# Attention softmax denominators moved to their own PSUM bank with column-tiled matmuls, packed V, a deeper probability ring and partial tile sums on VectorE

A Trainium2 kernel in raw Bass for eight cores, reviewed for correctness before it was run.

## The reference

~~~python
import numpy as np
import jax
import jax.numpy as jnp
def _softmax(x, axis=-1):
    return jax.nn.softmax(x, axis=axis)
def _gelu(x):
    return jax.nn.gelu(x, approximate=True)
def _silu(x):
    return jax.nn.silu(x)
def _sigmoid(x):
    return jax.nn.sigmoid(x)
def _layernorm(x, axis=-1, eps=1e-5):
    m = jnp.mean(x, axis=axis, keepdims=True)
    v = jnp.var(x, axis=axis, keepdims=True)
    return (x - m) / jnp.sqrt(v + eps)
def _scatter_add(tgt, idx, src, axis=0):
    return tgt.at[idx].add(src)
def _segment_sum(src, seg, n):
    return jax.ops.segment_sum(src, seg, n)
kernel_name = 'mk_recurrent_d1_jaxref_1024_2796e7'
def setup_inputs(seed: int = 0):
    np.random.seed(seed)
    _w = jnp.asarray
    def _L0_attn_setup():
        import jax, jax.numpy as jnp
        import numpy as np
        PALACE_N = 64
        PALACE_BLOCK = 8
        def _palace_base():
            pid = jnp.arange(PALACE_N) // PALACE_BLOCK
            intra = pid[:, None] == pid[None, :]
            return jnp.where(intra, 1.0, 0.5).astype(jnp.float32)
        def _get_mask(T, inter_palace_weight):
            base = _palace_base()
            ii = jnp.arange(T) % PALACE_N
            base_T = base[ii[:, None], ii[None, :]]
            intra = (base_T == 1.0).astype(jnp.float32)
            inter = (base_T < 1.0).astype(jnp.float32)
            return intra + jax.nn.sigmoid(inter_palace_weight) * inter
        key = jax.random.key(seed)
        ks = jax.random.split(key, 5)
        B, T, D = (4, 2048, 1024)
        x = jax.random.normal(ks[0], (B, T, D), dtype=jnp.float32)
        s = 1.0 / np.sqrt(D)
        Wq = jax.random.normal(ks[1], (D, D), dtype=jnp.float32) * s
        Wk = jax.random.normal(ks[2], (D, D), dtype=jnp.float32) * s
        Wv = jax.random.normal(ks[3], (D, D), dtype=jnp.float32) * s
        inter_palace_weight = jnp.float32(0.1)
        return {'x': x, 'Wq': Wq, 'Wk': Wk, 'Wv': Wv, 'inter_palace_weight': inter_palace_weight}
    _L0_attn_in = _L0_attn_setup()
    def _L0_ffn_setup():
        import jax, jax.numpy as jnp
        import numpy as np
        EPS = 1e-05
        def _quantize(W):
            gamma = jnp.mean(jnp.abs(W))
            return jnp.clip(jnp.round(W / (gamma + EPS)), -1.0, 1.0)
        key = jax.random.key(seed)
        k_x, k_w1, k_b1, k_w2, k_b2 = jax.random.split(key, 5)
        n_embd = 1024
        d_ff = 4 * n_embd
        B, S = (4, 4096)
        bound1 = 1.0 / np.sqrt(n_embd)
        bound2 = 1.0 / np.sqrt(d_ff)
        x = jax.random.normal(k_x, (B, S, n_embd), dtype=jnp.float32)
        W1 = jax.random.uniform(k_w1, (d_ff, n_embd), jnp.float32, -bound1, bound1)
        b1 = jax.random.uniform(k_b1, (d_ff,), jnp.float32, -bound1, bound1)
        W2 = jax.random.uniform(k_w2, (n_embd, d_ff), jnp.float32, -bound2, bound2)
        b2 = jax.random.uniform(k_b2, (n_embd,), jnp.float32, -bound2, bound2)
        return {'x': x, 'W1': W1, 'b1': b1, 'W2': W2, 'b2': b2}
    _L0_ffn_in = _L0_ffn_setup()
    _d = {
        "L0_attn_x": _L0_attn_in["x"],
        "L0_attn_Wq": _L0_attn_in["Wq"],
        "L0_attn_Wk": _L0_attn_in["Wk"],
        "L0_attn_Wv": _L0_attn_in["Wv"],
        "L0_attn_inter_palace_weight": _L0_attn_in["inter_palace_weight"],
        "L0_ffn_W1": _L0_ffn_in["W1"],
        "L0_ffn_b1": _L0_ffn_in["b1"],
        "L0_ffn_W2": _L0_ffn_in["W2"],
        "L0_ffn_b2": _L0_ffn_in["b2"],
    }
    _x0 = _d["L0_attn_x"]
    _d["L0_attn_x"] = jax.random.normal(jax.random.fold_in(jax.random.key(seed), 1), (8, 2048, 1024), dtype=_x0.dtype)
    del _x0
    return _d
def reference(L0_attn_x, L0_attn_Wq, L0_attn_Wk, L0_attn_Wv, L0_attn_inter_palace_weight, L0_ffn_W1, L0_ffn_b1, L0_ffn_W2, L0_ffn_b2):
    def _L0_attn_ref(x, Wq, Wk, Wv, inter_palace_weight):
        import jax, jax.numpy as jnp
        import numpy as np
        PALACE_N = 64
        PALACE_BLOCK = 8
        def _palace_base():
            pid = jnp.arange(PALACE_N) // PALACE_BLOCK
            intra = pid[:, None] == pid[None, :]
            return jnp.where(intra, 1.0, 0.5).astype(jnp.float32)
        def _get_mask(T, inter_palace_weight):
            base = _palace_base()
            ii = jnp.arange(T) % PALACE_N
            base_T = base[ii[:, None], ii[None, :]]
            intra = (base_T == 1.0).astype(jnp.float32)
            inter = (base_T < 1.0).astype(jnp.float32)
            return intra + jax.nn.sigmoid(inter_palace_weight) * inter
        B, T, D = x.shape
        H = 16
        hd = D // H
        scale = hd ** (-0.5)
        pmask = _get_mask(T, inter_palace_weight)
        q = (x @ Wq.T).reshape(B, T, H, hd)
        k = (x @ Wk.T).reshape(B, T, H, hd)
        v = (x @ Wv.T).reshape(B, T, H, hd)
        attn = jnp.einsum('bqhd,bkhd->bhqk', q, k) * scale
        attn = attn * pmask[None, None, :, :]
        attn = jax.nn.softmax(attn, axis=-1)
        attn = jnp.nan_to_num(attn, nan=0.0)
        out = jnp.einsum('bhqk,bkhd->bqhd', attn, v)
        return out.reshape(B, T, D)
    def _L0_ffn_ref(x, W1, b1, W2, b2):
        import jax, jax.numpy as jnp
        import numpy as np
        EPS = 1e-05
        def _quantize(W):
            gamma = jnp.mean(jnp.abs(W))
            return jnp.clip(jnp.round(W / (gamma + EPS)), -1.0, 1.0)
        Wq1 = _quantize(W1)
        Wq2 = _quantize(W2)
        h = jax.nn.relu(jnp.einsum('bsd,fd->bsf', x, Wq1) + b1)
        out = jnp.einsum('bsf,df->bsd', h, Wq2) + b2
        return out
    x = L0_attn_x
    xn = _layernorm(x, axis=-1)
    s = _L0_attn_ref(xn, L0_attn_Wq, L0_attn_Wk, L0_attn_Wv, L0_attn_inter_palace_weight)
    g = _silu(_L0_ffn_ref(xn, L0_ffn_W1, L0_ffn_b1, L0_ffn_W2, L0_ffn_b2))
    x = x + s * g
    return x
~~~

## The kernel before

This version passed the check below.

~~~python
import contextlib
import numpy as np
import concourse.bass as bass
import concourse.mybir as mybir
from concourse.bass_utils import run_bass_kernel_spmd
F32 = mybir.dt.float32
BF16 = mybir.dt.bfloat16
AF = mybir.ActivationFunctionType
ALU = mybir.AluOpType
AX = mybir.AxisListType
T, D, F = 2048, 1024, 4096
H, HD = 16, 64
HP = H // 2
DC = D // 128
KC = T // 128
TS = T // 512
NQ = 4
FCQ = F // NQ // 128
NITP = HP * TS
NGR = NITP * KC // 2
NGAM = F * D // (128 * 2048)
ARENA = 206816
XR = 4
PR = 4
QR = 4
SR = 3
GR = 3
ER = 8
PRE = [("K", 0, 0), ("Q", 0), ("K", 0, 1), ("K", 0, 2), ("K", 0, 3)]
FFN = []
for _q in range(NQ):
    FFN += [("F1", _q, fc, ts) for fc in range(FCQ) for ts in range(TS)]
    FFN += [("F2", _q, dc, ts) for dc in range(DC) for ts in range(TS)]
F_OF = {u: i for i, u in enumerate(FFN)}
THR_SLOT = (30, 58)
FFN_FROM = 32
def build_slots():
    slot = [None] * NGR
    for i in range(1, NITP):
        slot[8 * i - 3] = ("Q", i)
    for hp in range(1, HP):
        for ts, back in enumerate((16, 13, 10, 7)):
            slot[32 * hp - back] = ("K", hp, ts)
    for k in range(2):
        assert slot[THR_SLOT[k]] is None
        slot[THR_SLOT[k]] = ("THR", k)
    free = [g for g in range(NGR) if slot[g] is None]
    vs = [("V", tc) for tc in range(KC)]
    fs = list(FFN)
    for g in free:
        if vs:
            slot[g] = vs.pop(0)
        elif g >= FFN_FROM:
            slot[g] = fs.pop(0)
    return slot, fs
SLOT, TAIL = build_slots()
UNITS = PRE + [u for u in SLOT if u is not None] + TAIL
NPRE = len(PRE)
NATT = len(UNITS) - len(TAIL)
U_OF = {u: i for i, u in enumerate(UNITS)}
LASTF2 = [("F2", NQ - 1, dc, ts) for dc in range(DC) for ts in range(TS)]
BANK = [6 + i % 2 if i < NATT else (i - NATT) % 8 for i in range(len(UNITS))]
ON_ACT = {u for u in TAIL if u[0] == "F1"} | set(LASTF2)
EV_AT = {}
_n = [0, 0]
for _u in UNITS:
    _n[_u in ON_ACT] += 1
    EV_AT[_u] = _n[_u in ON_ACT]
GAM_AT = {}
for _i in range(NGAM):
    GAM_AT.setdefault(4 + (3 * _i) // 2, []).append(_i)
for _i in range(NGAM):
    GAM_AT.setdefault(29 + (7 * _i) // 4, []).append(NGAM + _i)
THR_EV = {THR_SLOT[0] + 1: 0, THR_SLOT[1] + 1: 1}
NQZ = len(FFN) // 4
def quant_after(f):
    return f // 4 + 2 if f % 4 == 1 and f // 4 + 2 < NQZ else None
STAGE = []
for _g in range(NGR + 1):
    STAGE += [("gam", i) for i in GAM_AT.get(_g, [])]
    if THR_EV.get(_g) == 0:
        STAGE += [("qz", 0), ("qz", 1)]
    if _g >= 1 and SLOT[_g - 1] in F_OF:
        if quant_after(F_OF[SLOT[_g - 1]]) is not None:
            STAGE.append(("qz", quant_after(F_OF[SLOT[_g - 1]])))
for _u in TAIL:
    if quant_after(F_OF[_u]) is not None:
        STAGE.append(("qz", quant_after(F_OF[_u])))
assert len(STAGE) == 2 * NGAM + NQZ
def perm_for(t):
    pid = (np.arange(t) % 64) // 8
    return np.argsort(pid, kind="stable")
def build_nc():
    nc = bass.Bass("TRN2", target_bir_lowering=False)
    xP = nc.dram_tensor("xP", [T, D], F32, kind="ExternalInput").ap()
    xT = nc.dram_tensor("xT", [D, T], F32, kind="ExternalInput").ap()
    wqd = nc.dram_tensor("wqb", [HP * 128, DC * 128], F32, kind="ExternalInput").ap()
    wkd = nc.dram_tensor("wkb", [HP * 128, DC * 128], F32, kind="ExternalInput").ap()
    wvd = nc.dram_tensor("wvb", [2 * 128, DC * 512], F32, kind="ExternalInput").ap()
    w1d = nc.dram_tensor("w1b", [F, D], F32, kind="ExternalInput").ap()
    w2d = nc.dram_tensor("w2b", [F, D], F32, kind="ExternalInput").ap()
    b1d = nc.dram_tensor("b1r", [128, F // 128], F32, kind="ExternalInput").ap()
    b2d = nc.dram_tensor("b2r", [128, DC], F32, kind="ExternalInput").ap()
    ipwd = nc.dram_tensor("ipw", [128, 1], F32, kind="ExternalInput").ap()
    idd = nc.dram_tensor("ident", [128, 128], BF16, kind="ExternalInput").ap()
    outT = nc.dram_tensor("outT", [D, T], F32, kind="ExternalOutput").ap()
    arena = nc.alloc_sbuf_tensor("arena", [128, ARENA], mybir.dt.uint8).ap()
    def at(off, cols, dtype):
        return arena[0:128, off:off + cols * (2 if dtype == BF16 else 4)].bitcast(dtype)
    vt = at(2 * T, HP * KC * 192, BF16)
    s_of = [at(0 if p == 0 else 2 * T + 2 * KC * 192 * (p - 1), T, BF16) for p in range(HP)]
    o = 2 * T + 2 * HP * KC * 192
    o_xn = o
    xn = at(o, DC * T, BF16)
    o += 2 * DC * T
    o_att = o
    qb = [at(o + 2048 * i, 1024, BF16) for i in range(2)]
    o += 4096
    kb = [at(o + 2 * T * i, T, BF16) for i in range(2)]
    o += 4 * T
    pt = [at(o + 2048 * i, 1024, BF16) for i in range(PR)]
    o += 2048 * PR
    wq = at(o, 1024, BF16)
    wk = at(o + 2048, 1024, BF16)
    o += 4096
    un = [at(o + 1024 * i, 512, BF16) for i in range(2)]
    lnd = at(o + 2048, 512, F32)
    rcp = at(o + 4096, 512, BF16)
    o += 5120
    xr = [at(o_xn + 2048 * i, 512, F32) for i in range(ER)]
    ot = [at(o_att + 2048 * i, 512, F32) for i in range(ER)]
    cb = at(o_att + 2048 * ER, 512, F32)
    gb = [at(o_att + 2048 * ER + 2048 + 1024 * i, 512, BF16) for i in range(2)]
    assert o_att + 2048 * ER + 4096 <= o
    o_y = o
    y = at(o, DC * T, BF16)
    o += 2 * DC * T
    o_h = o
    h = at(o, FCQ * T, BF16)
    o += 2 * FCQ * T
    gam = [at(o_y + 8192 * i, 2048, F32) for i in range(GR)]
    wv = [at(o_h + 20480, DC * 512, BF16), at(o_y + 8192 * GR, DC * 512, BF16)]
    xs = [at(o_h + 4096 * i, 1024, F32) for i in range(XR)]
    xh = [at(o_h + 16384 + 2048 * i, 1024, BF16) for i in range(2)]
    stg = [at(o + 4096 * i, 1024, F32) for i in range(SR)]
    o += 4096 * SR
    wz = [at(o + 2048 * i, 1024, BF16) for i in range(QR)]
    o += 2048 * QR
    lt = at(o, 1024, BF16)
    o += 2048
    ident = at(o, 128, BF16)
    o += 256
    b1r = at(o, F // 128, F32)
    o += 128
    b2r = at(o, DC, F32)
    o += 32
    gred = at(o, 2 * NGAM, F32)
    o += 128
    gsum = [at(o + 32 * i, 1, F32) for i in range(2)]
    thr = [at(o + 64 + 32 * i, 1, F32) for i in range(2)]
    thrn = [at(o + 128 + 32 * i, 1, F32) for i in range(2)]
    o += 192
    onesf = at(o, 128, F32)
    o += 512
    ipwt, sge, sgp, sig, epsT = [at(o + 32 * i, 1, F32) for i in range(5)]
    o += 160
    bst = [at(o + 64 * i, 12, F32) for i in range(2)]
    o += 128
    bmv = [at(o + 32 * i, 2, F32) for i in range(2)]
    lnv = [at(o + 64 + 32 * i, 1, F32) for i in range(2)]
    rsd = [at(o + 128 + 32 * i, 1, F32) for i in range(2)]
    o += 192
    biasm4 = at(o, 1, F32)
    o += 32
    assert o <= ARENA, o
    PS = nc.alloc_psum_tensor("PS", [128, 4096], F32).ap()
    PSh = PS.bitcast(BF16)
    def bank(i):
        return PS[:, 512 * i:512 * (i + 1)]
    def v_a(hp, kc):
        return vt[:, 192 * (hp * KC + kc):192 * (hp * KC + kc) + 128]
    def v_b(hp, kc):
        return vt[:, 192 * (hp * KC + kc) + 64:192 * (hp * KC + kc) + 192]
    def v_heads(half, kc):
        return vt.rearrange("p (h k a c) -> p h k a c", h=HP, k=KC, a=3)[:, 4 * half:4 * half + 4, kc, 0:3:2, :]
    es = contextlib.ExitStack()
    def sem(name):
        return es.enter_context(nc.semaphore(name))
    d_id, d_b1, d_b2, d_ipw = sem("d_id"), sem("d_b1"), sem("d_b2"), sem("d_ipw")
    d_x = [sem(f"d_x{i}") for i in range(XR)]
    d_wv = [sem(f"d_wv{i}") for i in range(2)]
    d_wq, d_wk = sem("d_wq"), sem("d_wk")
    d_gam = [sem(f"d_gam{i}") for i in range(GR)]
    d_stg = [sem(f"d_stg{i}") for i in range(SR)]
    d_xr = [sem(f"d_xr{i}") for i in range(ER)]
    d_out = [sem(f"d_out{i}") for i in range(ER)]
    p_tr, p_v, p_u, p_s, p_pv = sem("p_tr"), sem("p_v"), sem("p_u"), sem("p_s"), sem("p_pv")
    a_sg, a_lnv, a_rs, a_xn, a_v = sem("a_sg"), sem("a_lnv"), sem("a_rs"), sem("a_xn"), sem("a_v")
    a_exp, a_ln, a_rc, a_u = sem("a_exp"), sem("a_ln"), sem("a_rc"), sem("a_u")
    v_c, v_sg, v_st, v_mv, v_xh = sem("v_c"), sem("v_sg"), sem("v_st"), sem("v_mv"), sem("v_xh")
    v_u, v_n, v_s = sem("v_u"), sem("v_n"), sem("v_s")
    v_gam, v_gs, v_thr, v_lt, v_qz = sem("v_gam"), sem("v_gs"), sem("v_thr"), sem("v_lt"), sem("v_qz")
    v_cb, v_o = sem("v_cb"), sem("v_o")
    def wait_out_of_psum(e, units):
        on_v = [EV_AT[u] for u in units if u not in ON_ACT]
        on_a = [EV_AT[u] for u in units if u in ON_ACT]
        if on_v:
            e.wait_ge(v_u, max(on_v))
        if on_a:
            e.wait_ge(a_u, max(on_a))
    def sync_program(e):
        e.dma_start(out=xs[0][:], in_=xP[0:128, :]).then_inc(d_x[0], 16)
        e.dma_start(out=ident[:], in_=idd[:]).then_inc(d_id, 16)
        e.dma_start(out=ipwt[:], in_=ipwd[:]).then_inc(d_ipw, 16)
        e.dma_start(out=b1r[:], in_=b1d[:]).then_inc(d_b1, 16)
        e.dma_start(out=b2r[:], in_=b2d[:]).then_inc(d_b2, 16)
        for tc in range(1, KC):
            if tc >= XR:
                e.wait_ge(v_xh, tc - XR + 1)
            e.dma_start(out=xs[tc % XR][:], in_=xP[tc * 128:(tc + 1) * 128, :]).then_inc(d_x[tc % XR], 16)
        for kind, i in STAGE:
            if kind == "gam":
                src = (w1d if i < NGAM else w2d)[256 * (i % NGAM):256 * (i % NGAM + 1), :]
                if i >= GR:
                    e.wait_ge(v_gam, i - GR + 1)
                e.dma_start(out=gam[i % GR][:], in_=src.rearrange("(b p) n -> p b n", p=128)
                            ).then_inc(d_gam[i % GR], 16)
            else:
                qi, j = i // 16, i % 16
                row = (qi * 8 + j % 8) * 128
                if i >= SR:
                    e.wait_ge(v_qz, i - SR + 1)
                e.dma_start(out=stg[i % SR][:], in_=(w1d if j < 8 else w2d)[row:row + 128, :]
                            ).then_inc(d_stg[i % SR], 16)
    def gpsimd_program(e):
        e.dma_start(out=wv[0][:], in_=wvd[0:128, :]).then_inc(d_wv[0], 16)
        e.dma_start(out=wk[:], in_=wkd[0:128, :]).then_inc(d_wk, 16)
        e.dma_start(out=wq[:], in_=wqd[0:128, :]).then_inc(d_wq, 16)
        e.wait_ge(v_xh, KC - 4)
        e.dma_start(out=wv[1][:], in_=wvd[128:256, :]).then_inc(d_wv[1], 16)
        for hp in range(1, HP):
            e.wait_ge(p_u, U_OF[("K", hp - 1, TS - 1)] + 1)
            e.dma_start(out=wk[:], in_=wkd[hp * 128:(hp + 1) * 128, :]).then_inc(d_wk, 16)
            e.wait_ge(p_u, U_OF[("Q", hp * TS - 1)] + 1)
            e.dma_start(out=wq[:], in_=wqd[hp * 128:(hp + 1) * 128, :]).then_inc(d_wq, 16)
        e.wait_ge(v_s, NITP)
        e.wait_ge(p_u, U_OF[("F1", NQ - 1, FCQ - 1, TS - 1)] + 1)
        for i in range(len(LASTF2) + ER):
            if i >= ER:
                n = i - ER
                dc, ts = LASTF2[n][2], LASTF2[n][3]
                e.wait_ge(v_o, n + 1)
                e.dma_start(out=outT[dc * 128:(dc + 1) * 128, ts * 512:(ts + 1) * 512],
                            in_=ot[n % ER][:]).then_inc(d_out[n % ER], 16)
            if i < len(LASTF2):
                dc, ts = LASTF2[i][2], LASTF2[i][3]
                e.dma_start(out=xr[i % ER][:], in_=xT[dc * 128:(dc + 1) * 128, ts * 512:(ts + 1) * 512]
                            ).then_inc(d_xr[i % ER], 16)
        for i in range(ER):
            e.wait_ge(d_out[i], 16 * (len(LASTF2) // ER))
    def tensor_program(e):
        def unit(u):
            i = U_OF[u]
            out = bank(BANK[i])
            before = [j for j in range(i) if BANK[j] == BANK[i]]
            if before:
                wait_out_of_psum(e, [UNITS[before[-1]]])
            if u[0] == "K":
                hp, ts = u[1], u[2]
                if ts == 0:
                    e.wait_ge(d_wk, 16 * (hp + 1))
                for c in range(DC):
                    mm = e.matmul(out, wk[:, c * 128:(c + 1) * 128],
                                  xn[:, c * T + ts * 512:c * T + (ts + 1) * 512],
                                  start=(c == 0), stop=(c == DC - 1))
            elif u[0] == "Q":
                hp, ts = u[1] // TS, u[1] % TS
                if ts == 0:
                    e.wait_ge(d_wq, 16 * (hp + 1))
                for c in range(DC):
                    mm = e.matmul(out, wq[:, c * 128:(c + 1) * 128],
                                  xn[:, c * T + ts * 512:c * T + (ts + 1) * 512],
                                  start=(c == 0), stop=(c == DC - 1))
            elif u[0] == "V":
                tc = u[1]
                if tc == 0:
                    e.wait_ge(d_wv[1], 16)
                for c in range(DC):
                    mm = e.matmul(out, xn[:, c * T + tc * 128:c * T + (tc + 1) * 128],
                                  wv[1][:, c * 512:(c + 1) * 512],
                                  start=(c == 0), stop=(c == DC - 1))
            elif u[0] == "THR":
                e.wait_ge(v_gs, u[1] + 1)
                mm = e.matmul(out[:, 0:1], onesf[:], gsum[u[1]][:], start=True, stop=True)
            elif u[0] == "F1":
                n = F_OF[u] // 4
                ts = u[3]
                if ts == 0:
                    e.wait_ge(v_qz, n + 1)
                for c in range(DC):
                    mm = e.matmul(out, wz[n % QR][:, c * 128:(c + 1) * 128],
                                  xn[:, c * T + ts * 512:c * T + (ts + 1) * 512],
                                  start=(c == 0), stop=(c == DC - 1))
            else:
                n = F_OF[u] // 4
                qi, dc, ts = u[1], u[2], u[3]
                last = qi == NQ - 1
                if ts == 0:
                    e.wait_ge(v_qz, n + 1)
                if dc == 0:
                    wait_out_of_psum(e, [("F1", qi, fc, ts) for fc in range(FCQ)])
                if last:
                    wait_out_of_psum(e, [("F2", qi - 1, dc, ts)])
                    e.matmul(out, ident[:], y[:, dc * T + ts * 512:dc * T + (ts + 1) * 512],
                             start=True, stop=False)
                for c in range(FCQ):
                    mm = e.matmul(out, wz[n % QR][:, c * 128:(c + 1) * 128],
                                  h[:, c * T + ts * 512:c * T + (ts + 1) * 512],
                                  start=(c == 0 and not last), stop=(c == FCQ - 1))
            mm.then_inc(p_u, 1)
        def transposes(tc):
            e.wait_ge(v_xh, tc + 1)
            if tc >= 2:
                e.wait_ge(a_xn, tc - 1)
            for c in range(DC):
                mm = e.transpose(PSh[:, 1024 * (tc % 2) + 128 * c:1024 * (tc % 2) + 128 * (c + 1)],
                                 xh[tc % 2][:, c * 128:(c + 1) * 128], ident[:])
            mm.then_inc(p_tr, 1)
        def v_first(tc):
            e.wait_ge(a_xn, tc + 1)
            if tc >= 2:
                e.wait_ge(a_v, tc - 1)
            for c in range(DC):
                mm = e.matmul(bank(2 + tc % 2), xn[:, c * T + tc * 128:c * T + (tc + 1) * 128],
                              wv[0][:, c * 512:(c + 1) * 512], start=(c == 0), stop=(c == DC - 1))
            mm.then_inc(p_v, 1)
        e.wait_ge(d_id, 16)
        for tc in range(KC):
            transposes(tc)
            if tc == 1:
                e.wait_ge(d_wv[0], 16)
            if tc >= 1:
                v_first(tc - 1)
            if tc >= 4 and tc % 4 == 0:
                unit(("K", 0, tc // 4 - 1))
                if tc == 4:
                    unit(("Q", 0))
        v_first(KC - 1)
        unit(("K", 0, TS - 1))
        def scores(g):
            itp, j = g // 8, g % 8
            hp, qs = itp // TS, itp % TS
            if g == 0:
                e.wait_ge(a_xn, KC)
                e.wait_ge(a_v, KC)
            if j == 0:
                wait_out_of_psum(e, [("Q", itp)])
            if j % 2 == 0 and qs == 0:
                wait_out_of_psum(e, [("K", hp, j // 2)])
            q0, q1 = 256, 768
            step = None
            if j // 2 == qs:
                q0, step = (0, 512) if j % 2 == 0 else (256, 512)
            for kc in (2 * j, 2 * j + 1):
                gi = itp * KC + kc
                b = 2 * (kc % 2)
                if gi >= 2:
                    e.wait_ge(a_exp, gi - 1)
                for hh in range(2):
                    rows = slice(64 * hh, 64 * hh + 64)
                    if step is None:
                        rhs = qb[itp % 2][rows, q0:q1]
                    else:
                        rhs = qb[itp % 2].rearrange("p (b s c) -> p b s c", b=2, s=2)[rows, :, q0 // 256, :]
                    mm = e.matmul(bank(b + hh), kb[hp % 2][rows, kc * 128:(kc + 1) * 128], rhs,
                                  start=True, stop=True, tile_position=(64 * hh, 0))
                mm.then_inc(p_s, 1)
        def pv(g):
            itp, j = g // 8, g % 8
            hp = itp // TS
            if j == 0 and itp >= 1:
                e.wait_ge(v_n, 2 * itp)
                e.wait_ge(a_ln, 2 * itp)
            if g == HP // 2 * TS * 8:
                wait_out_of_psum(e, [("V", tc) for tc in range(KC)])
            for kc in (2 * j, 2 * j + 1):
                gi = itp * KC + kc
                e.wait_ge(a_exp, gi + 1)
                e.matmul(bank(4), v_a(hp, kc), pt[gi % PR][:, 0:512], start=(kc == 0), stop=(kc == KC - 1))
                e.matmul(bank(5), v_b(hp, kc), pt[gi % PR][:, 512:1024], start=(kc == 0),
                         stop=(kc == KC - 1)).then_inc(p_pv, 1)
        e.wait_ge(v_c, 4)
        for g in range(NGR):
            scores(g)
            if g >= 1:
                pv(g - 1)
            if SLOT[g] is not None:
                unit(SLOT[g])
        pv(NGR - 1)
        for n, u in enumerate(TAIL):
            if n == 0:
                e.wait_ge(a_exp, NITP * KC)
            if n == 4:
                e.wait_ge(v_n, 2 * NITP)
                e.wait_ge(a_ln, 2 * NITP)
            unit(u)
    def scalar_program(e):
        e.wait_ge(d_ipw, 16)
        e.activation(out=sge[:], in_=ipwt[:], func=AF.Exp, scale=-1.0).then_inc(a_sg, 1)
        def to_xn(tc):
            e.wait_ge(p_tr, tc + 1)
            e.activation(out=xn.rearrange("p (c t) -> p c t", c=DC)[:, :, tc * 128:(tc + 1) * 128],
                         in_=PSh[:, 1024 * (tc % 2):1024 * (tc % 2 + 1)].rearrange("p (c t) -> p c t", c=DC),
                         func=AF.Copy).then_inc(a_xn, 1)
        def to_vt(tc):
            e.wait_ge(p_v, tc + 1)
            e.activation(out=v_heads(0, tc), in_=bank(2 + tc % 2).rearrange("p (h a c) -> p h a c", h=4, a=2),
                         func=AF.Copy).then_inc(a_v, 1)
        e.wait_ge(v_c, 2)
        for tc in range(KC):
            e.wait_ge(v_mv, tc + 1)
            e.activation(out=lnv[tc % 2][:], in_=bmv[tc % 2][:, 1:2], func=AF.Ln,
                         bias=epsT[:, 0:1]).then_inc(a_lnv, 1)
            e.wait_ge(a_lnv, tc + 1)
            if tc >= 2:
                e.wait_ge(v_xh, tc - 1)
            e.activation(out=rsd[tc % 2][:], in_=lnv[tc % 2][:], func=AF.Exp, scale=-0.5).then_inc(a_rs, 1)
            if tc >= 1:
                to_xn(tc - 1)
            if tc >= 2:
                to_vt(tc - 2)
        to_xn(KC - 1)
        to_vt(KC - 2)
        to_vt(KC - 1)
        def exps(gi):
            b = 1024 * (gi % 2)
            e.wait_ge(p_s, gi + 1)
            if gi >= PR:
                e.wait_ge(p_pv, gi - PR + 1)
            e.activation(out=pt[gi % PR][:], in_=PS[:, b:b + 1024], func=AF.Exp,
                         scale=0.125, bias=biasm4[:, 0:1]).then_inc(a_exp, 1)
        def ln_den(itp):
            e.wait_ge(p_pv, (itp + 1) * KC)
            e.activation(out=lnd[0:64, :], in_=bank(4)[64:128, :], func=AF.Ln).then_inc(a_ln, 1)
            e.activation(out=lnd[64:128, :], in_=bank(5)[0:64, :], func=AF.Ln).then_inc(a_ln, 1)
        def recip(itp):
            e.wait_ge(a_ln, 2 * itp + 2)
            if itp >= 1:
                e.wait_ge(v_s, itp)
            e.activation(out=rcp[:], in_=lnd[:], func=AF.Exp, scale=-1.0).then_inc(a_rc, 1)
        for g in range(NGR):
            exps(2 * g)
            if g >= 8 and g % 8 == 0:
                ln_den(g // 8 - 1)
            exps(2 * g + 1)
            if g >= 8 and g % 8 == 1:
                recip(g // 8 - 1)
        ln_den(NITP - 1)
        recip(NITP - 1)
        e.wait_ge(d_b1, 16)
        for u in TAIL:
            if u[0] == "F1":
                qi, fc, ts = u[1], u[2], u[3]
                e.wait_ge(p_u, U_OF[u] + 1)
                e.activation(out=h[:, fc * T + ts * 512:fc * T + (ts + 1) * 512], in_=bank(BANK[U_OF[u]]),
                             func=AF.Relu, bias=b1r[:, qi * FCQ + fc:qi * FCQ + fc + 1]).then_inc(a_u, 1)
            elif u in ON_ACT:
                n = LASTF2.index(u)
                e.wait_ge(p_u, U_OF[u] + 1)
                if n >= 2:
                    e.wait_ge(v_cb, n - 1)
                else:
                    e.wait_ge(v_s, NITP)
                e.activation(out=gb[n % 2][:], in_=bank(BANK[U_OF[u]]), func=AF.Silu).then_inc(a_u, 1)
    def vector_program(e):
        e.memset(epsT[:], 1e-5).then_inc(v_c, 1)
        e.memset(biasm4[:], -4.0).then_inc(v_c, 1)
        e.memset(vt.rearrange("p (h a c) -> p h a c", a=3, c=64)[:, :, 1, :], 1.0).then_inc(v_c, 1)
        e.memset(onesf[:], 1.0).then_inc(v_c, 1)
        def stats(tc):
            e.wait_ge(d_x[tc % XR], 16 * (tc // XR + 1))
            for i in range(2):
                e.bn_stats(out=bst[tc % 2][:, 6 * i:6 * i + 6],
                           in_=xs[tc % XR][:, 512 * i:512 * i + 512]).then_inc(v_st, 1)
            e.wait_ge(v_st, 2 * tc + 2)
            if tc >= 2:
                e.wait_ge(a_lnv, tc - 1)
            e.bn_aggr(out=bmv[tc % 2][:], in_=bst[tc % 2][:]).then_inc(v_mv, 1)
        def normalise(tc):
            e.wait_ge(a_rs, tc + 1)
            e.wait_ge(v_mv, tc + 1)
            if tc >= 2:
                e.wait_ge(p_tr, tc - 1)
            e.tensor_scalar(out=xh[tc % 2][:], in0=xs[tc % XR][:], scalar1=bmv[tc % 2][:, 0:1],
                            scalar2=rsd[tc % 2][:, 0:1], op0=ALU.subtract, op1=ALU.mult).then_inc(v_xh, 1)
        def out_of_psum(u):
            i = U_OF[u]
            src = bank(BANK[i])
            e.wait_ge(p_u, i + 1)
            if u[0] == "K":
                hp, ts = u[1], u[2]
                if hp >= 2:
                    e.wait_ge(p_s, (hp - 1) * TS * KC)
                e.tensor_copy(out=kb[hp % 2][:, ts * 512:(ts + 1) * 512], in_=src).then_inc(v_u, 1)
            elif u[0] == "Q":
                itp = u[1]
                if itp == 0:
                    e.wait_ge(v_sg, 2)
                if itp >= 2:
                    e.wait_ge(p_s, (itp - 1) * KC)
                e.tensor_single_scalar(out=qb[itp % 2][:, 256:768], in_=src, scalar=sig[:, 0:1], op=ALU.mult)
                e.tensor_copy(out=qb[itp % 2].rearrange("p (a c) -> p a c", a=4)[:, 0:4:3, :],
                              in_=src.rearrange("p (a c) -> p a c", a=2)).then_inc(v_u, 1)
            elif u[0] == "V":
                e.tensor_copy(out=v_heads(1, u[1]), in_=src.rearrange("p (h a c) -> p h a c", h=4, a=2)).then_inc(v_u, 1)
            elif u[0] == "THR":
                k = u[1]
                e.tensor_scalar(out=thr[k][:], in0=src[:, 0:1], scalar1=0.5 / (D * F), scalar2=0.5e-5,
                                op0=ALU.mult, op1=ALU.add).then_inc(v_u, 1)
                e.wait_ge(v_u, EV_AT[u])
                e.tensor_single_scalar(out=thrn[k][:], in_=thr[k][:], scalar=-1.0, op=ALU.mult).then_inc(v_thr, 1)
            elif u[0] == "F1":
                qi, fc, ts = u[1], u[2], u[3]
                if F_OF[u] == 0:
                    e.wait_ge(d_b1, 16)
                e.tensor_scalar(out=h[:, fc * T + ts * 512:fc * T + (ts + 1) * 512], in0=src,
                                scalar1=b1r[:, qi * FCQ + fc:qi * FCQ + fc + 1], scalar2=0.0,
                                op0=ALU.add, op1=ALU.max).then_inc(v_u, 1)
            else:
                qi, dc, ts = u[1], u[2], u[3]
                yt = y[:, dc * T + ts * 512:dc * T + (ts + 1) * 512]
                if qi == 0:
                    if (dc, ts) == (0, 0):
                        e.wait_ge(d_b2, 16)
                    e.tensor_single_scalar(out=yt, in_=src, scalar=b2r[:, dc:dc + 1], op=ALU.add).then_inc(v_u, 1)
                else:
                    e.wait_ge(v_u, EV_AT[("F2", qi - 1, dc, ts)])
                    e.tensor_tensor(out=yt, in0=yt, in1=src, op=ALU.add).then_inc(v_u, 1)
        def absolute_sum(i):
            e.wait_ge(d_gam[i % GR], 16 * (i // GR + 1))
            e.tensor_reduce(out=gred[:, i:i + 1], in_=gam[i % GR][:], axis=AX.X, op=ALU.add,
                            apply_absolute_value=True).then_inc(v_gam, 1)
            if i % NGAM == NGAM - 1:
                k = i // NGAM
                e.wait_ge(v_gam, i + 1)
                e.tensor_reduce(out=gsum[k][:], in_=gred[:, k * NGAM:(k + 1) * NGAM], axis=AX.X,
                                op=ALU.add).then_inc(v_gs, 1)
        def quantise(n):
            k = n // 8 % 2
            e.wait_ge(v_thr, k + 1)
            e.wait_ge(d_stg[n % SR], 16 * (n // SR + 1))
            if n >= 1:
                e.wait_ge(v_qz, n)
            e.tensor_single_scalar(out=lt[:], in_=stg[n % SR][:], scalar=thrn[k][:, 0:1],
                                   op=ALU.is_lt).then_inc(v_lt, 1)
            e.wait_ge(v_lt, n + 1)
            if n >= QR:
                e.wait_ge(p_u, U_OF[FFN[4 * (n - QR) + 3]] + 1)
            e.scalar_tensor_tensor(out=wz[n % QR][:], in0=stg[n % SR][:], scalar=thr[k][:, 0:1], in1=lt[:],
                                   op0=ALU.is_gt, op1=ALU.subtract).then_inc(v_qz, 1)
        def numerators(itp):
            e.wait_ge(p_pv, (itp + 1) * KC)
            e.tensor_copy(out=un[itp % 2][0:64, :], in_=bank(4)[0:64, :]).then_inc(v_n, 1)
            e.tensor_copy(out=un[itp % 2][64:128, :], in_=bank(5)[64:128, :]).then_inc(v_n, 1)
        def attended(itp):
            hp, qs = itp // TS, itp % TS
            e.wait_ge(a_rc, itp + 1)
            e.wait_ge(v_n, 2 * itp + 2)
            e.tensor_tensor(out=s_of[hp][:, qs * 512:(qs + 1) * 512], in0=un[itp % 2][:],
                            in1=rcp[:], op=ALU.mult).then_inc(v_s, 1)
        def result(n):
            dc, ts = LASTF2[n][2], LASTF2[n][3]
            e.wait_ge(a_u, EV_AT[LASTF2[n]])
            if n == 0:
                e.wait_ge(v_s, NITP)
            if n >= 1:
                e.wait_ge(v_o, n)
            e.tensor_tensor(out=cb[:], in0=gb[n % 2][:], in1=s_of[dc][:, ts * 512:(ts + 1) * 512],
                            op=ALU.mult).then_inc(v_cb, 1)
            e.wait_ge(d_xr[n % ER], 16 * (n // ER + 1))
            if n >= ER:
                e.wait_ge(d_out[n % ER], 16 * (n // ER))
            e.wait_ge(v_cb, n + 1)
            e.tensor_tensor(out=ot[n % ER][:], in0=cb[:], in1=xr[n % ER][:], op=ALU.add).then_inc(v_o, 1)
        stats(0)
        for tc in range(KC):
            if tc + 1 < KC:
                stats(tc + 1)
            normalise(tc)
            if tc == 0:
                e.wait_ge(a_sg, 1)
                e.tensor_single_scalar(out=sgp[:], in_=sge[:], scalar=1.0, op=ALU.add).then_inc(v_sg, 1)
                e.wait_ge(v_sg, 1)
                e.reciprocal(out=sig[:], in_=sgp[:]).then_inc(v_sg, 1)
            if tc >= 6 and tc % 4 == 2:
                out_of_psum(("K", 0, tc // 4 - 1))
                if tc == 6:
                    out_of_psum(("Q", 0))
        out_of_psum(("K", 0, TS - 1))
        for g in range(NGR + 1):
            done = SLOT[g - 1] if g >= 1 else None
            if done is not None:
                out_of_psum(done)
            if g >= 8 and g % 8 == 0:
                numerators(g // 8 - 1)
            if g >= 8 and g % 8 == 2:
                attended(g // 8 - 1)
            for i in GAM_AT.get(g, []):
                absolute_sum(i)
            if THR_EV.get(g) == 0:
                quantise(0)
                quantise(1)
            if done in F_OF and quant_after(F_OF[done]) is not None:
                quantise(quant_after(F_OF[done]))
        attended(NITP - 1)
        for u in TAIL:
            if u not in ON_ACT:
                out_of_psum(u)
            elif u[0] == "F2":
                result(LASTF2.index(u))
            if quant_after(F_OF[u]) is not None:
                quantise(quant_after(F_OF[u]))
    with nc.Block() as block:
        block.tensor(tensor_program)
        block.scalar(scalar_program)
        block.vector(vector_program)
        block.sync(sync_program)
        block.gpsimd(gpsimd_program)
    es.close()
    return nc
def _blocks(wT, rows, cols):
    k, n = wT.shape[0] // rows, wT.shape[1] // cols
    return np.ascontiguousarray(wT.reshape(k, rows, n, cols).transpose(2, 1, 0, 3)).reshape(n * rows, k * cols)
def _prep_inputs(x, Wq, Wk, Wv, ipw, W1, b1, W2, b2):
    import ml_dtypes
    perm = perm_for(T)
    wqb = _blocks(np.asarray(Wq, dtype=np.float32).T, 128, 128)
    wkb = _blocks(np.asarray(Wk, dtype=np.float32).T, 128, 128)
    wvb = _blocks(np.asarray(Wv, dtype=np.float32).T, 128, 512)
    w1b = _blocks(np.asarray(W1, dtype=np.float32).T, 128, 128)
    w2T = np.asarray(W2, dtype=np.float32).T
    w2b = np.concatenate([_blocks(w2T[q * (F // NQ):(q + 1) * (F // NQ)], 128, 128) for q in range(NQ)])
    b1r = np.ascontiguousarray(np.asarray(b1, dtype=np.float32).reshape(F // 128, 128).T)
    b2r = np.ascontiguousarray(np.asarray(b2, dtype=np.float32).reshape(D // 128, 128).T)
    ipw_ = np.full((128, 1), np.asarray(ipw, dtype=np.float32).reshape(()), dtype=np.float32)
    ident = np.eye(128, dtype=ml_dtypes.bfloat16)
    x = np.asarray(x, dtype=np.float32)
    in_maps = []
    for c in range(x.shape[0]):
        xP = np.ascontiguousarray(x[c][perm])
        in_maps.append({"xP": xP, "xT": np.ascontiguousarray(xP.T), "wqb": wqb, "wkb": wkb, "wvb": wvb,
                        "w1b": w1b, "w2b": w2b, "b1r": b1r, "b2r": b2r, "ipw": ipw_, "ident": ident})
    return in_maps, perm
def kernel(L0_attn_x, L0_attn_Wq, L0_attn_Wk, L0_attn_Wv, L0_attn_inter_palace_weight,
           L0_ffn_W1, L0_ffn_b1, L0_ffn_W2, L0_ffn_b2):
    in_maps, perm = _prep_inputs(L0_attn_x, L0_attn_Wq, L0_attn_Wk, L0_attn_Wv,
                                 L0_attn_inter_palace_weight, L0_ffn_W1, L0_ffn_b1,
                                 L0_ffn_W2, L0_ffn_b2)
    nc = build_nc()
    B = len(in_maps)
    res = run_bass_kernel_spmd(nc, in_maps, core_ids=list(range(B)))
    out = np.empty((B, T, D), dtype=np.float32)
    for c in range(B):
        out[c][perm] = np.asarray(res.results[c]["outT"]).T
    return out
~~~

## The change

The change drops the columns of ones stored beside V, so V shrinks to 128 columns per block and the numerators of both heads fill one PSUM bank through four 32-column matmuls. Denominators accumulate in a second bank from a 32-column tile of ones. For the first seven query blocks they come straight from the probability tiles, and after that from pairwise tile sums made on VectorE, which halves that TensorE work. The probability ring grows from four to six tiles, the exponent's bias becomes an immediate, and the logarithm and reciprocal run on one denominator per head, copied out to fill 128 partitions.

~~~diff
--- before.py
+++ after.py
@@ -20,9 +20,11 @@
 NGR = NITP * KC // 2
 NGAM = F * D // (128 * 2048)
 ARENA = 206816
 XR = 4
-PR = 4
+PR = 6
+TR = 4
+NRAW = 7
 QR = 4
 SR = 3
 GR = 3
 ER = 8
@@ -106,11 +108,11 @@
     outT = nc.dram_tensor("outT", [D, T], F32, kind="ExternalOutput").ap()
     arena = nc.alloc_sbuf_tensor("arena", [128, ARENA], mybir.dt.uint8).ap()
     def at(off, cols, dtype):
         return arena[0:128, off:off + cols * (2 if dtype == BF16 else 4)].bitcast(dtype)
-    vt = at(2 * T, HP * KC * 192, BF16)
-    s_of = [at(0 if p == 0 else 2 * T + 2 * KC * 192 * (p - 1), T, BF16) for p in range(HP)]
-    o = 2 * T + 2 * HP * KC * 192
+    vt = at(2 * T, HP * KC * 128, BF16)
+    s_of = [at(2 * T * p, T, BF16) for p in range(HP)]
+    o = 2 * T + 2 * HP * KC * 128
     o_xn = o
     xn = at(o, DC * T, BF16)
     o += 2 * DC * T
     o_att = o
@@ -119,8 +121,10 @@
     kb = [at(o + 2 * T * i, T, BF16) for i in range(2)]
     o += 4 * T
     pt = [at(o + 2048 * i, 1024, BF16) for i in range(PR)]
     o += 2048 * PR
+    tt = [at(o + 2048 * i, 1024, BF16) for i in range(TR)]
+    o += 2048 * TR
     wq = at(o, 1024, BF16)
     wk = at(o + 2048, 1024, BF16)
     o += 4096
     un = [at(o + 1024 * i, 512, BF16) for i in range(2)]
@@ -169,21 +173,26 @@
     bmv = [at(o + 32 * i, 2, F32) for i in range(2)]
     lnv = [at(o + 64 + 32 * i, 1, F32) for i in range(2)]
     rsd = [at(o + 128 + 32 * i, 1, F32) for i in range(2)]
     o += 192
-    biasm4 = at(o, 1, F32)
-    o += 32
+    ones32 = at(o, 32, BF16)
+    o += 64
     assert o <= ARENA, o
     PS = nc.alloc_psum_tensor("PS", [128, 4096], F32).ap()
     PSh = PS.bitcast(BF16)
     def bank(i):
         return PS[:, 512 * i:512 * (i + 1)]
-    def v_a(hp, kc):
-        return vt[:, 192 * (hp * KC + kc):192 * (hp * KC + kc) + 128]
-    def v_b(hp, kc):
-        return vt[:, 192 * (hp * KC + kc) + 64:192 * (hp * KC + kc) + 192]
     def v_heads(half, kc):
-        return vt.rearrange("p (h k a c) -> p h k a c", h=HP, k=KC, a=3)[:, 4 * half:4 * half + 4, kc, 0:3:2, :]
+        return vt.rearrange("p (h k c) -> p h k c", h=HP, k=KC)[:, 4 * half:4 * half + 4, kc, :]
+    def t_at(g):
+        return g - 8 * NRAW + 1
+    DEN = [("raw", g) for g in range(8 * NRAW)] + [("sum", g) for g in range(8 * NRAW, NGR, 2)]
+    DEN_AT = {}
+    for n, (kind, g) in enumerate(DEN):
+        DEN_AT.setdefault(g + 2 if kind == "raw" else g + 3, []).append(n)
+    DEN_OF = {g: n + 1 for n, (kind, g) in enumerate(DEN)}
+    def den_end(itp):
+        return DEN_OF[8 * itp + (7 if itp < NRAW else 6)]
     es = contextlib.ExitStack()
     def sem(name):
         return es.enter_context(nc.semaphore(name))
     d_id, d_b1, d_b2, d_ipw = sem("d_id"), sem("d_b1"), sem("d_b2"), sem("d_ipw")
@@ -193,13 +202,14 @@
     d_gam = [sem(f"d_gam{i}") for i in range(GR)]
     d_stg = [sem(f"d_stg{i}") for i in range(SR)]
     d_xr = [sem(f"d_xr{i}") for i in range(ER)]
     d_out = [sem(f"d_out{i}") for i in range(ER)]
-    p_tr, p_v, p_u, p_s, p_pv = sem("p_tr"), sem("p_v"), sem("p_u"), sem("p_s"), sem("p_pv")
+    p_tr, p_v, p_u, p_s, p_pv, p_d = sem("p_tr"), sem("p_v"), sem("p_u"), sem("p_s"), sem("p_pv"), sem("p_d")
     a_sg, a_lnv, a_rs, a_xn, a_v = sem("a_sg"), sem("a_lnv"), sem("a_rs"), sem("a_xn"), sem("a_v")
     a_exp, a_ln, a_rc, a_u = sem("a_exp"), sem("a_ln"), sem("a_rc"), sem("a_u")
     v_c, v_sg, v_st, v_mv, v_xh = sem("v_c"), sem("v_sg"), sem("v_st"), sem("v_mv"), sem("v_xh")
-    v_u, v_n, v_s = sem("v_u"), sem("v_n"), sem("v_s")
+    v_u, v_n, v_s, v_t = sem("v_u"), sem("v_n"), sem("v_s"), sem("v_t")
+    v_dc, v_d, v_rc = sem("v_dc"), sem("v_d"), sem("v_rc")
     v_gam, v_gs, v_thr, v_lt, v_qz = sem("v_gam"), sem("v_gs"), sem("v_thr"), sem("v_lt"), sem("v_qz")
     v_cb, v_o = sem("v_cb"), sem("v_o")
     def wait_out_of_psum(e, units):
         on_v = [EV_AT[u] for u in units if u not in ON_ACT]
@@ -378,32 +388,56 @@
         def pv(g):
             itp, j = g // 8, g % 8
             hp = itp // TS
             if j == 0 and itp >= 1:
-                e.wait_ge(v_n, 2 * itp)
-                e.wait_ge(a_ln, 2 * itp)
+                e.wait_ge(v_n, itp)
             if g == HP // 2 * TS * 8:
                 wait_out_of_psum(e, [("V", tc) for tc in range(KC)])
             for kc in (2 * j, 2 * j + 1):
                 gi = itp * KC + kc
                 e.wait_ge(a_exp, gi + 1)
-                e.matmul(bank(4), v_a(hp, kc), pt[gi % PR][:, 0:512], start=(kc == 0), stop=(kc == KC - 1))
-                e.matmul(bank(5), v_b(hp, kc), pt[gi % PR][:, 512:1024], start=(kc == 0),
-                         stop=(kc == KC - 1)).then_inc(p_pv, 1)
-        e.wait_ge(v_c, 4)
+                for q in range(4):
+                    col = 128 * (hp * KC + kc) + 32 * q
+                    mm = e.matmul(bank(4)[32 * q:32 * q + 32, :], vt[:, col:col + 32],
+                                  pt[gi % PR][:, 512 * (q // 2):512 * (q // 2) + 512],
+                                  start=(kc == 0), stop=(kc == KC - 1), tile_position=(0, 32 * q))
+                mm.then_inc(p_pv, 1)
+        def den(n):
+            kind, g = DEN[n]
+            itp = g // 8
+            first = g % 8 == 0
+            last = g % 8 == (7 if kind == "raw" else 6)
+            if first and itp >= 1:
+                e.wait_ge(v_d, itp)
+            if kind == "raw":
+                two = [pt[(2 * g) % PR], pt[(2 * g + 1) % PR]]
+            else:
+                two = [tt[g % TR], tt[(g + 1) % TR]]
+                e.wait_ge(v_t, t_at(g + 1))
+            for q in range(4):
+                mm = e.matmul(bank(5)[32 * q:32 * q + 32, :], ones32[:],
+                              two[q // 2][:, 512 * (q % 2):512 * (q % 2) + 512],
+                              start=first, stop=last, tile_position=(0, 32 * q))
+            mm.then_inc(p_d, 1)
+        e.wait_ge(v_c, 3)
         for g in range(NGR):
             scores(g)
             if g >= 1:
                 pv(g - 1)
+            for n in DEN_AT.get(g, []):
+                den(n)
             if SLOT[g] is not None:
                 unit(SLOT[g])
         pv(NGR - 1)
         for n, u in enumerate(TAIL):
             if n == 0:
                 e.wait_ge(a_exp, NITP * KC)
+            if n == 1:
+                den(len(DEN) - 1)
             if n == 4:
-                e.wait_ge(v_n, 2 * NITP)
-                e.wait_ge(a_ln, 2 * NITP)
+                e.wait_ge(v_n, NITP)
+            if n == 5:
+                e.wait_ge(v_d, NITP)
             unit(u)
     def scalar_program(e):
         e.wait_ge(d_ipw, 16)
         e.activation(out=sge[:], in_=ipwt[:], func=AF.Exp, scale=-1.0).then_inc(a_sg, 1)
@@ -413,11 +447,11 @@
                          in_=PSh[:, 1024 * (tc % 2):1024 * (tc % 2 + 1)].rearrange("p (c t) -> p c t", c=DC),
                          func=AF.Copy).then_inc(a_xn, 1)
         def to_vt(tc):
             e.wait_ge(p_v, tc + 1)
-            e.activation(out=v_heads(0, tc), in_=bank(2 + tc % 2).rearrange("p (h a c) -> p h a c", h=4, a=2),
+            e.activation(out=v_heads(0, tc), in_=bank(2 + tc % 2).rearrange("p (h c) -> p h c", h=4),
                          func=AF.Copy).then_inc(a_v, 1)
-        e.wait_ge(v_c, 2)
+        e.wait_ge(v_c, 1)
         for tc in range(KC):
             e.wait_ge(v_mv, tc + 1)
             e.activation(out=lnv[tc % 2][:], in_=bmv[tc % 2][:, 1:2], func=AF.Ln,
                          bias=epsT[:, 0:1]).then_inc(a_lnv, 1)
@@ -436,25 +470,31 @@
             b = 1024 * (gi % 2)
             e.wait_ge(p_s, gi + 1)
             if gi >= PR:
                 e.wait_ge(p_pv, gi - PR + 1)
+                old = (gi - PR) // 2
+                if old < 8 * NRAW:
+                    e.wait_ge(p_d, DEN_OF[old])
+                else:
+                    e.wait_ge(v_t, t_at(old))
             e.activation(out=pt[gi % PR][:], in_=PS[:, b:b + 1024], func=AF.Exp,
-                         scale=0.125, bias=biasm4[:, 0:1]).then_inc(a_exp, 1)
+                         scale=0.125, bias=-4.0).then_inc(a_exp, 1)
         def ln_den(itp):
-            e.wait_ge(p_pv, (itp + 1) * KC)
-            e.activation(out=lnd[0:64, :], in_=bank(4)[64:128, :], func=AF.Ln).then_inc(a_ln, 1)
-            e.activation(out=lnd[64:128, :], in_=bank(5)[0:64, :], func=AF.Ln).then_inc(a_ln, 1)
+            e.wait_ge(v_d, itp + 1)
+            e.activation(out=lnd[0:64, :], in_=lnd[0:64, :], func=AF.Ln).then_inc(a_ln, 1)
         def recip(itp):
-            e.wait_ge(a_ln, 2 * itp + 2)
+            e.wait_ge(a_ln, itp + 1)
             if itp >= 1:
                 e.wait_ge(v_s, itp)
-            e.activation(out=rcp[:], in_=lnd[:], func=AF.Exp, scale=-1.0).then_inc(a_rc, 1)
+            for hh in range(2):
+                e.activation(out=rcp[64 * hh:64 * hh + 32, :], in_=lnd[32 * hh:32 * hh + 32, :], func=AF.Exp,
+                             scale=-1.0).then_inc(a_rc, 1)
         for g in range(NGR):
             exps(2 * g)
-            if g >= 8 and g % 8 == 0:
+            if g >= 8 and g % 8 == 2:
                 ln_den(g // 8 - 1)
             exps(2 * g + 1)
-            if g >= 8 and g % 8 == 1:
+            if g >= 8 and g % 8 == 2:
                 recip(g // 8 - 1)
         ln_den(NITP - 1)
         recip(NITP - 1)
         e.wait_ge(d_b1, 16)
@@ -473,10 +513,9 @@
                     e.wait_ge(v_s, NITP)
                 e.activation(out=gb[n % 2][:], in_=bank(BANK[U_OF[u]]), func=AF.Silu).then_inc(a_u, 1)
     def vector_program(e):
         e.memset(epsT[:], 1e-5).then_inc(v_c, 1)
-        e.memset(biasm4[:], -4.0).then_inc(v_c, 1)
-        e.memset(vt.rearrange("p (h a c) -> p h a c", a=3, c=64)[:, :, 1, :], 1.0).then_inc(v_c, 1)
+        e.memset(ones32[:], 1.0).then_inc(v_c, 1)
         e.memset(onesf[:], 1.0).then_inc(v_c, 1)
         def stats(tc):
             e.wait_ge(d_x[tc % XR], 16 * (tc // XR + 1))
             for i in range(2):
@@ -511,9 +550,9 @@
                 e.tensor_single_scalar(out=qb[itp % 2][:, 256:768], in_=src, scalar=sig[:, 0:1], op=ALU.mult)
                 e.tensor_copy(out=qb[itp % 2].rearrange("p (a c) -> p a c", a=4)[:, 0:4:3, :],
                               in_=src.rearrange("p (a c) -> p a c", a=2)).then_inc(v_u, 1)
             elif u[0] == "V":
-                e.tensor_copy(out=v_heads(1, u[1]), in_=src.rearrange("p (h a c) -> p h a c", h=4, a=2)).then_inc(v_u, 1)
+                e.tensor_copy(out=v_heads(1, u[1]), in_=src.rearrange("p (h c) -> p h c", h=4)).then_inc(v_u, 1)
             elif u[0] == "THR":
                 k = u[1]
                 e.tensor_scalar(out=thr[k][:], in0=src[:, 0:1], scalar1=0.5 / (D * F), scalar2=0.5e-5,
                                 op0=ALU.mult, op1=ALU.add).then_inc(v_u, 1)
@@ -559,14 +598,30 @@
             e.scalar_tensor_tensor(out=wz[n % QR][:], in0=stg[n % SR][:], scalar=thr[k][:, 0:1], in1=lt[:],
                                    op0=ALU.is_gt, op1=ALU.subtract).then_inc(v_qz, 1)
         def numerators(itp):
             e.wait_ge(p_pv, (itp + 1) * KC)
-            e.tensor_copy(out=un[itp % 2][0:64, :], in_=bank(4)[0:64, :]).then_inc(v_n, 1)
-            e.tensor_copy(out=un[itp % 2][64:128, :], in_=bank(5)[64:128, :]).then_inc(v_n, 1)
+            e.tensor_copy(out=un[itp % 2][:], in_=bank(4)).then_inc(v_n, 1)
+        def tile_sum(g):
+            e.wait_ge(a_exp, 2 * g + 2)
+            if g - TR >= 8 * NRAW:
+                e.wait_ge(p_d, DEN_OF[(g - TR) // 2 * 2])
+            e.tensor_tensor(out=tt[g % TR][:], in0=pt[(2 * g) % PR][:], in1=pt[(2 * g + 1) % PR][:],
+                            op=ALU.add).then_inc(v_t, 1)
+        def denominators(itp):
+            e.wait_ge(p_d, den_end(itp))
+            if itp >= 1:
+                e.wait_ge(a_rc, 2 * itp)
+            e.tensor_copy(out=lnd[0:64, :], in_=bank(5)[64:128, :]).then_inc(v_dc, 1)
+            e.wait_ge(v_dc, itp + 1)
+            e.tensor_tensor(out=lnd[0:64, :], in0=lnd[0:64, :], in1=bank(5)[0:64, :], op=ALU.add).then_inc(v_d, 1)
         def attended(itp):
             hp, qs = itp // TS, itp % TS
-            e.wait_ge(a_rc, itp + 1)
-            e.wait_ge(v_n, 2 * itp + 2)
+            e.wait_ge(a_rc, 2 * itp + 2)
+            for hh in range(2):
+                e.tensor_copy(out=rcp[64 * hh + 32:64 * hh + 64, :],
+                              in_=rcp[64 * hh:64 * hh + 32, :]).then_inc(v_rc, 1)
+            e.wait_ge(v_rc, 2 * itp + 2)
+            e.wait_ge(v_n, itp + 1)
             e.tensor_tensor(out=s_of[hp][:, qs * 512:(qs + 1) * 512], in0=un[itp % 2][:],
                             in1=rcp[:], op=ALU.mult).then_inc(v_s, 1)
         def result(n):
             dc, ts = LASTF2[n][2], LASTF2[n][3]
@@ -602,19 +657,26 @@
             if done is not None:
                 out_of_psum(done)
             if g >= 8 and g % 8 == 0:
                 numerators(g // 8 - 1)
-            if g >= 8 and g % 8 == 2:
+            if g > 8 * NRAW:
+                tile_sum(g - 1)
+            if g >= 8 and g % 8 == 1:
+                denominators(g // 8 - 1)
+            if g >= 8 and g % 8 == 4:
                 attended(g // 8 - 1)
             for i in GAM_AT.get(g, []):
                 absolute_sum(i)
             if THR_EV.get(g) == 0:
                 quantise(0)
                 quantise(1)
             if done in F_OF and quant_after(F_OF[done]) is not None:
                 quantise(quant_after(F_OF[done]))
-        attended(NITP - 1)
-        for u in TAIL:
+        for n, u in enumerate(TAIL):
+            if n == 2:
+                denominators(NITP - 1)
+            if n == 5:
+                attended(NITP - 1)
             if u not in ON_ACT:
                 out_of_psum(u)
             elif u[0] == "F2":
                 result(LASTF2.index(u))
~~~

## The check

The check is the build for the chip, then a run in the instruction-level simulator with its race detector on. The run must end, and the outputs must be finite and agree with the reference within bounds. The ways it can end:

A. it passes
B. a data race: two accesses to the same memory (SBUF, PSUM or DRAM) that nothing orders, a PSUM bank conflict among them
C. a semaphore race: a wait that different increments can meet, or an increment or clear that is not ordered with a wait and can change what the wait sees
D. deadlock or hang: instructions wait on each other for ever, whether the build finds the cycle, the simulator stops, or the run times out
E. NaN or inf turns up in an output or on the way
F. wrong values: finite, but they differ from the reference by more than the check allows
G. a read of memory that was never written or still holds another tile's data, or an access out of bounds
H. the build refuses the kernel: no space, an operand or instruction that the hardware rules do not allow, or a check of the builder such as low-precision accumulation
I. the chip stops the program with an error

## The review, before the run

**Layout.** `vt` now takes 32768 bytes from 4096. `s_of[p]` at `2 * T * p` lies on `vt` of pair p-1, which is dead by then: `numerators` waits `p_pv` before `attended` writes. `pt` is at 81920..94208 and `tt` ends at 102400. The total is 201472, below 206816. `cb` and `gb` alias `pt[2]` and `pt[3]`. Their first writes follow `v_s >= NITP`, and behind that lie `p_pv` 512 and the last `p_d`.

**Bank 4.** Quadrant q takes V columns 32q with moving half `q // 2`, giving head 0 on partitions 0-63 and head 1 on 64-127. `start` clears only the quadrant that the matmul writes, as the Trainium skill's "PSUM — Partial Sum Buffer" page states, so four groups share the bank safely. Reuse waits `v_n >= itp`, with one increment per block.

**Bank 5.** Rows 0-31 plus 64-95 hold head 0, and 32-63 plus 96-127 hold head 1. `denominators` adds the two halves. It waits `den_end(itp)`: 8·itp+8 for raw blocks, and the count at group 8·itp+6 afterwards. The next `start` waits `v_d >= itp`. The `v_dc` wait orders the copy before the add.

**`pt` ring.** `exps(gi)` overwrites tile gi-6, of group g-3. It waits `p_pv`, and then `p_d` (groups below 56) or `v_t >= old-55`. Raw `den(g-3)` is issued in TensorE trip g-1, before `scores(g)`, so no cycle arises. At the changeover `exps(117)` waits `p_d` 56 and `exps(118)` waits `v_t` 1, both correct.

**`tt` ring.** `tile_sum(g)` waits for the den pair that holds g-4, issued at trip g-1 or g-2. Sum `den(g)` runs at trip g+3 and waits `t_at(g+1)`, met in VectorE trip g+2. There are 200 sums, and the last den waits for 200.

**Cycle through the logarithm.** `ln_den(itp-1)` in ScalarE trip 8·itp+2 waits on `denominators` in VectorE trip 8·itp+1. That needs the den in TensorE trip 8·itp+1, which needs exponents only through trip 8·itp. This closes.

**`lnd`, `rcp` and `un`.** `denominators(itp)` waits `a_rc >= 2*itp`, two increments per block. `recip(itp)` waits `v_s >= itp` before rewriting `rcp`. The VectorE copies into `rcp` follow `a_rc`, so they are ordered after the earlier multiply. `v_rc >= 2*itp+2` covers both copies. `un` is reused two blocks later, behind the same `a_rc`/`v_s` chain. Partitions 64-127 of `lnd` are no longer read.

**Tail.** 170 FFN units fit in the slots, so the tail opens with 22 VectorE-evacuated F2 units. The final den goes before unit 1, `denominators(31)` before VectorE unit 2, and `attended(31)` before unit 5. Bank 4 (n=4) waits `v_n` 32 and bank 5 (n=5) waits `v_d` 32. ScalarE runs its last `ln_den` and `recip` before any tail F1, and no unit through n=5 needs a tail F1.

**Startup.** Three `v_c` increments remain. ScalarE needs only the first (`epsT`), and TensorE waits for 3. V now fills every column of `vt`, so the missing memset leaves no hole.

**Numerics.** `tt` rounds a pair sum to bf16, a small error averaged over 1024 pairs. The denominator is positive before `Ln`.

**Operands.** All partition starts are 0, 32, 64 or 96 with legal extents. Each VectorE op has at most one PSUM input, and two SBUF inputs always start in the same quadrant.

**Least trusted.** `bias=-4.0` replaces a memset tile. The skill's "ScalarE: Activation LUTs" page gives immediates as a legal bias, but no line of this kernel shows the builder accepting a nonzero one. Second is `tile_position=(0, 96)` with 128 rows. The tensor engine page lists 96 as a legal start, and the output partitions match.

Chances: A 77%, B 6%, C 1%, D 3%, E 1%, F 3%, G 1%, H 7%, I 1%.

Forecast: A.

## The result

The version passed the check. It also gave the right result on a Trainium2 chip.

## Which parts matter

Each of these was run through the same check:

- the change without its part at lines 563 to 616 (from `e.tensor_copy(out=un[itp % 2][0:64, :], in_=bank(4)[0:64, :]).then_inc`) of the kernel before: failed with a data race ("PsumBankConflict: PSUM bank conflict (core 0): DVE READ(PS) and the earlier PE WRITE(PS) both use PSUM bank 5, partitions 64-95, and nothing orders them: the earlier instruction is PE instruction #487 and engine DVE is only synchronized with PE instructions through #484. Two engines may not access one 2048-byte PSUM bank within the same 32-partition quadrant at the same time, reads included and whether or not their bytes overlap (here partitions 64-95 on PE and 64-127 on DVE): the bank is one single-ported RAM per partition and the hardware does not arbi")

## Why

**Bank 5 is the place that the evidence decides.** Before the change, `numerators` read `bank(5)[64:128, :]` after waiting only for `p_pv`. Now TensorE's `den` writes bank 5 and trails the numerators. A raw `den(g)` is issued in trip g+2, after `pv(g+1)`, so the `p_pv` count that `numerators` waits for does not cover the last two raw `den` calls of the block. The new `denominators` waits `e.wait_ge(p_d, den_end(itp))`, and the next block's first `den` waits `e.wait_ge(v_d, itp)`. Each side therefore waits for the other's completion.

The run that kept the rest of the change but left VectorE's `numerators`, `attended`, main loop and tail in their old form failed exactly here. It reported "DVE READ(PS) and the earlier PE WRITE(PS) both use PSUM bank 5, partitions 64-95", with VectorE synchronised "only" through #484.

The number can be counted out:

- 128 transposes, 128 first-half V matmuls and 40 for K and Q before the loop.
- 36 score matmuls in trips 0 to 8.
- 64 for `pv(0)` to `pv(7)`.
- 24 for six `den` calls.
- 64 for the eight units of trips 0 to 7.

That is 484, the last matmul of `pv(7)`, which takes `p_pv` to 16. The next four belong to the `den` of group 6. Its third has q = 2 and writes partitions 64-95, which matches #487.

**Bank 4.** `pv` waits `v_n >= itp`, and `numerators` now increments once per block with one copy of the whole bank. Four groups stay open in the bank, one per 32-partition quadrant. The Trainium skill's "PSUM — Partial Sum Buffer" page measures groups in different quadrants as independent. Keeping the old count `2 * itp` would have asked for increments that come only after the matmuls it holds back (not run).

**The `pt` ring.** `pt` now has a second reader, `den` or `tile_sum`. `exps` therefore adds `e.wait_ge(p_d, DEN_OF[old])` or `e.wait_ge(v_t, t_at(old))`. At the switch, gi = 117 gives group 55 and `p_d` 56, while gi = 118 gives group 56 and `v_t` 1. For a raw `den` the wait on `p_s` already gives this order, since TensorE issues that `den` one trip before the scores that the exponent reads. The `v_t` wait covers a read on another engine, VectorE's `tile_sum`.

**The `tt` ring.** `tile_sum(g)` waits for the `den` of the pair that holds g-4. That `den` is issued in TensorE trip g-1 or g-2, while the sum runs in VectorE trip g+1. So no cycle forms.

**Heads.** `pv` selects the head with `q // 2`, and `den` with `q % 2`. Bank 5 thus holds head 0 on rows 0-31 and 64-95. Adding the upper half to the lower leaves head 0 in `lnd[0:32]` and head 1 in `lnd[32:64]`. `recip` moves these to rows 0 and 64, and the two copies in `attended` fill rows 32 and 96. This matches the head order of `un`. Using one selector in both places would have given finite wrong values (not run).

**Tail.** The last `den` lies past the loop, since 254 + 3 is 257, so it is issued explicitly at n = 1. `denominators(NITP - 1)` follows before VectorE's unit n = 2, and bank 5 is reused at n = 5 behind `v_d`.

**What is not settled.** One part was removed, and it covers several things at once. The two rings, the head order and the tail rest on the passing run and on reading.

## On a chip

This version also gave the right result on a Trainium2 chip, so the bank sharing, the column tiles and the immediate bias are confirmed for that run. The PSUM page of the skill says colliding reads mostly return wrong data, and sometimes without an error near the edge of the overlap. One correct run therefore supports the `p_d` and `v_d` ordering but does not replace it, and nothing shown gives the speed.

## The review in hindsight

The forecast was right. The deciding step was the bank 5 paragraph: "It waits `den_end(itp)`: 8·itp+8 for raw blocks, and the count at group 8·itp+6 afterwards. The next `start` waits `v_d >= itp`." The run with that part of VectorE's code in its old form failed with a conflict on that bank.

One count was wrong. "170 FFN units fit in the slots, so the tail opens with 22 VectorE-evacuated F2 units" should read 172 and 20. `build_slots` leaves 195 free slots. Of these, 23 lie below `FFN_FROM`, where only V units go, so 172 of the 256 FFN units are placed and 84 remain, 64 of them in the last quarter. The conclusion survives, because only units n = 0 to 5 matter and all are F2.

The review gave the `p_d` count that `denominators` waits for, but not that `p_pv` would have been too early there because `den` trails `pv`. The doubt about `bias=-4.0` is closed by the build.

## What to carry to other kernels

When a PSUM bank passes from one stream of matmuls to another, give its reader a semaphore that the new stream raises. A count from the old stream may complete earlier, as `p_pv` did in the failing run. Treat any two engines in the same bank and 32-partition quadrant as needing an order, reads included. When a ring tile gains a second reader, check that the writer's wait covers that reader as well.
